# A change to a kernel

A Trainium2 kernel in Tile for eight cores. Each change is traced through the code before it is run; then its result is given, and at the end why.

## The inputs

From the reference program:

~~~python
kernel_name = 'mk_prb_d2_jaxref_r8_cb4391'
~~~

The reference program's inputs, by name, type and shape, before any split over the cores:

~~~text
L0_attn_x: bfloat16 [2, 1024, 128]
L0_attn_ln_w: bfloat16 [128]
L0_attn_ln_b: bfloat16 [128]
L0_attn_qkv_w: bfloat16 [384, 128]
L0_attn_qkv_b: bfloat16 [384]
L0_attn_out_w: bfloat16 [128, 128]
L0_attn_out_b: bfloat16 [128]
L0_ffn_gate_w: bfloat16 [128, 64]
L0_ffn_gate_b: bfloat16 [64]
L0_ffn_w1: bfloat16 [64, 128, 512]
L0_ffn_b1: bfloat16 [64, 512]
L0_ffn_w2: bfloat16 [64, 512, 128]
L0_ffn_b2: bfloat16 [64, 128]
L1_attn_W_rvk: bfloat16 [384, 128]
L1_attn_W_out: bfloat16 [128, 128]
L1_attn_time_decay: bfloat16 [128]
L1_attn_time_first: bfloat16 [128]
L1_ffn_Wg: bfloat16 [128, 8]
L1_ffn_W1: bfloat16 [8, 128, 256]
L1_ffn_b1: bfloat16 [8, 256]
L1_ffn_W2: bfloat16 [8, 256, 128]
L1_ffn_b2: bfloat16 [8, 128]
~~~

## The kernel

This version passes the check below. Parts that the changes do not touch are left out, as marked.

~~~python
import numpy as np
import ml_dtypes
import concourse.bass as bass
from concourse import mybir
F32 = mybir.dt.float32
BF = mybir.dt.bfloat16
I32 = mybir.dt.int32
AF = mybir.ActivationFunctionType
OP = mybir.AluOpType
AX = mybir.AxisListType
GROUPS = [list(range(8))]
LN2 = 0.6931471805599453
def input_shard_spec():
    e8 = ("core_a", "core_b", "hbm")
    return {
        "L0_ffn_w1": (e8, None, None),
        "L0_ffn_b1": (e8, None),
        "L0_ffn_w2": (e8, None, None),
        "L0_ffn_b2": (e8, None),
    }
def _consts():
    r = np.arange(128)
    ident = np.eye(128)
    us = (r[:, None] < r[None, :]).astype(np.float32)
    ones = np.ones((128, 128))
# ... lines 26 to 35 left out
    wt = wt.reshape(256, 128).astype(ml_dtypes.bfloat16)
    cf = np.zeros((128, 20 + 256), np.float32)
    for s in range(4):
        cf[:, s] = 16 * s + r // 8 - 128
    for e in range(8):
        cf[:, 4 + e] = r % 8 == e
    for v in range(8):
        cf[:, 12 + v] = (r // 8) % 8 == v
    cf[:, 20:] = np.arange(256)[None, :]
    c8 = np.zeros((128, 512 + 1024), np.float32)
    for e in range(8):
# ... lines 47 to 50 left out
    for me in range(8):
        for q in range(8):
            if q // 4 == me // 4 and q < me:
                ct[me, q] = (me - 1 - q) * 256
            else:
                ct[me, 8 + q] = -1.0e30
    return cb, cf, c8, ct, iota_c, wt
def kernel(tc, ins, outs):
    nc = tc.nc
    out = outs[0].rearrange("b n d -> (b n) d")
    xf = ins["L0_attn_x"].rearrange("b n d -> (b n) d")
    V, S, G, T = nc.vector, nc.scalar, nc.gpsimd, nc.tensor
    cb_np, cf_np, c8_np, ct_np, io_np, wt_np = _consts()
    d_cb = nc.inline_tensor(cb_np, "k_cb")
    scr = nc.dram_tensor("k_scr", [128, 2048], BF)
# ... lines 66 to 70 left out
    with tc.sbuf_pool(name="sb", bufs=1) as sb, \
            tc.sbuf_pool(name="wk", bufs=2) as wk, \
            tc.sbuf_pool(name="ep", bufs=3) as ep, \
            tc.psum_pool(name="pS", bufs=2) as pS, \
            tc.psum_pool(name="pO", bufs=1) as pO, \
            tc.psum_pool(name="pM", bufs=3) as pM:
        def st(shape, dt, name):
            return sb.tile(shape, dt, name=name)
        def ps1(shape=(128, 512), dt=F32):
            return pM.tile(list(shape), dt, name="m", tag="m")
        cols = [0.0]
        def MM(o, lhsT, rhs, **kw):
            n = 1
            for d in rhs.shape[1:]:
                n *= d
            cols[0] += n * lhsT.shape[0] / 128.0
            T.matmul(o, lhsT=lhsT, rhs=rhs, **kw)
        def ps2():
            return pS.tile([128, 1024], F32, name="S", tag="S")
        pid = nc.sync.partition_id()
        bat = pid // 4
        xs = st([128, 18, 128], BF, "xs")
        cb = st([128, 512], BF, "cb")
        S.dma_start(out=cb[:], in_=d_cb[:, :])
        qw = st([128, 3, 128], BF, "qw")
        S.dma_start(out=qw[:], in_=ins["L0_attn_qkv_w"].rearrange("(a p) d -> p a d", p=128))
        nc.sync.dma_start(out=xs[:, 0:8, :].rearrange("p (a j) d -> p a (j d)", j=2),
                          in_=xf[bass.ds(bat * 1024, 1024), :].rearrange("(a p j) d -> p a (j d)", p=128, j=2))
        nc.sync.dma_start(out=xs[:, 8:10, :], in_=xf[bass.ds(pid * 256, 256), :].rearrange("(p h) d -> p h d", h=2))
        nc.sync.dma_start(out=xs[:, 10:18, :].rearrange("p (a j) d -> p a (j d)", j=2),
                          in_=xf[bass.ds((1 - bat) * 1024, 1024), :].rearrange("(a p j) d -> p a (j d)", p=128, j=2))
        qbr = st([1, 384], BF, "qbr")
        S.dma_start(out=qbr[:], in_=ins["L0_attn_qkv_b"][:].unsqueeze(0))
        S.preload_act_table_set("natural_log_exp_and_others")
        lnw = st([128, 2], BF, "lnw")
        gw = st([128, 72], BF, "gw")
        qb = st([128, 1], BF, "qb")
        gbb = st([128, 72], BF, "gbb")
        cf = st([128, 276], F32, "cf")
        with nc.allow_non_contiguous_dma(reason="small parameter vectors"):
            G.dma_start(out=lnw[:, 0:1], in_=ins["L0_attn_ln_w"][:].unsqueeze(1))
            G.dma_start(out=lnw[:, 1:2], in_=ins["L0_attn_ln_b"][:].unsqueeze(1))
            G.dma_start(out=gw[:, 0:64], in_=ins["L0_ffn_gate_w"][:, :])
            G.dma_start(out=cf[:], in_=d_cf[:, :])
            nc.sync.dma_start(out=gw[:, 64:72], in_=ins["L0_ffn_gate_w"][:, bass.ds(pid * 8, 8)])
            nc.sync.dma_start(out=gbb[:, 64:72], in_=ins["L0_ffn_gate_b"][bass.ds(pid * 8, 8)].unsqueeze(0).to_broadcast([128, 8]))
            G.dma_start(out=gbb[:, 0:64], in_=ins["L0_ffn_gate_b"][:].unsqueeze(0).to_broadcast([128, 64]))
            G.dma_start(out=qb[:], in_=ins["L0_attn_qkv_b"][256:384].unsqueeze(1))
        wt = st([128, 128], BF, "wt")
        nc.sync.dma_start(out=wt[:], in_=d_wt[bass.ds(bat * 128, 128), :])
# ... lines 121 to 124 left out
        w1 = st([128, 8, 512], BF, "w1")
        nc.sync.dma_start(out=w1[:], in_=ins["L0_ffn_w1"].rearrange("e d h -> d e h"))
        w2 = st([128, 8, 4, 128], BF, "w2")
        nc.sync.dma_start(out=w2[:].rearrange("p e t d -> p e (t d)"),
                          in_=ins["L0_ffn_w2"].rearrange("e (p t) d -> p e (t d)", p=128))
        b1 = st([128, 512], BF, "b1")
        b2 = st([128, 128], BF, "b2")
        ow = st([128, 128], BF, "ow")
        nc.sync.dma_start(out=ow[:], in_=ins["L0_attn_out_w"][:, :])
        obb = st([128, 128], BF, "obb")
        nc.sync.dma_start(out=obb[:], in_=ins["L0_attn_out_b"][:].unsqueeze(0).to_broadcast([128, 128]))
        rw = st([128, 3, 128], BF, "rw")
        nc.sync.dma_start(out=rw[:], in_=ins["L1_attn_W_rvk"].rearrange("(a p) d -> p a d", p=128))
        row = st([128, 128], BF, "row")
        nc.sync.dma_start(out=row[:], in_=ins["L1_attn_W_out"][:, :])
        tdf = st([128, 2], BF, "tdf")
        with nc.allow_non_contiguous_dma(reason="small parameter vectors"):
            nc.sync.dma_start(out=tdf[:, 0:1], in_=ins["L1_attn_time_decay"][:].unsqueeze(1))
            nc.sync.dma_start(out=tdf[:, 1:2], in_=ins["L1_attn_time_first"][:].unsqueeze(1))
        wg = st([128, 8], BF, "wg")
        nc.sync.dma_start(out=wg[:], in_=ins["L1_ffn_Wg"][:, :])
        m1 = st([128, 8, 256], BF, "m1")
        nc.sync.dma_start(out=m1[:], in_=ins["L1_ffn_W1"].rearrange("e d h -> d e h"))
        m2 = st([128, 8, 2, 128], BF, "m2")
        nc.sync.dma_start(out=m2[:].rearrange("p e t d -> p e (t d)"),
                          in_=ins["L1_ffn_W2"].rearrange("e (p t) d -> p e (t d)", p=128))
        mb1 = st([128, 256], BF, "mb1")
        mb2 = st([128, 1024], BF, "mb2")
        ct = st([128, 16], F32, "ct")
        nc.sync.dma_start(out=ct[:], in_=d_ct[bass.ds(pid, 1), :].to_broadcast([128, 16]))
        ident = cb[:, 0:128]
        blk8 = cb[:, 128:256]
        us = cb[:, 256:384]
        ones = cb[:, 384:512]
        ind_e = c8[:, 0:512]
        sel8 = c8[:, 512:1536]
        epsc = st([128, 4], F32, "epsc")
        G.memset(epsc[:, 0:1], 1e-5)
        G.memset(epsc[:, 1:2], 1e-10)
        G.memset(epsc[:, 2:3], 8 * LN2)
        G.memset(epsc[:, 3:4], 1.0)
        zw = st([128, 1], BF, "zw")
        V.memset(zw[:], 0.0)
        def keep(o):
            MM(o[:, 0:256], lhsT=zw[:, 0:1].to_broadcast([128, 128]), rhs=ident[:, 0:1].to_broadcast([128, 256]), start=False, stop=False, skip_group_check=True)
        v32 = st([128, 8, 16, 32], BF, "v32")
        V.memset(v32[:], 0.0)
        V.memset(v32[:, :, :, 8:9], 1.0)
        def warm(n):
            t = ps1()
            for _ in range(n):
                T.matmul(t[:], lhsT=zw[:, 0:1].to_broadcast([128, 128]), rhs=zw[:, 0:1].to_broadcast([128, 512]), start=True, stop=True, skip_group_check=True)
        def stats(x_ap, n, name):
# ... lines 178 to 189 left out
            return mean, v
        def rstd(v, n, name, scale=1.0 / 128, eps=0):
            t = st([128, n], F32, name + "l")
            r = st([128, n], F32, name + "r")
            S.activation(t[:], v[:], AF.Ln, bias=epsc[:, eps:eps + 1], scale=scale)
            S.activation(r[:], t[:], AF.Exp, scale=-0.5)
            return r
        man = tc.manual_schedule(engines={mybir.EngineType.PE, mybir.EngineType.Activation, mybir.EngineType.DVE})
        man.__enter__()
        warm(5)
        pw = ps1([128, 1024], BF)
        for a in range(3):
# ... lines 202 to 215 left out
        def bn10(lo, hi):
            for i in range(lo, hi):
                V.bn_stats(s6a[:, i, :], xs[:, (i + 8) % 10, :])
        def stats10(lo, hi):
            z = slice(lo, hi)
            V.tensor_tensor(ad[:, z], s6a[:, z, 1], s6a[:, z, 4], op=OP.subtract)
            V.tensor_tensor(av[:, z], s6a[:, z, 2], s6a[:, z, 5], op=OP.add)
            V.scalar_tensor_tensor(ad[:, z], ad[:, z], 32.0, ad[:, z], op0=OP.mult, op1=OP.mult)
            V.tensor_tensor(av[:, z], av[:, z], ad[:, z], op=OP.add)
            V.tensor_tensor(am[:, z], s6a[:, z, 1], s6a[:, z, 4], op=OP.add)
            V.tensor_scalar(am[:, z], am[:, z], 0.5, None, op0=OP.mult)
        def rs10(lo, hi):
            z = slice(lo, hi)
            S.activation(al[:, z], av[:, z], AF.Ln, bias=epsc[:, 1:2], scale=(1 + 1e-5) / 128)
            S.activation(ar[:, z], al[:, z], AF.Exp, scale=-0.5)
        s6b = st([128, 8, 6], F32, "s6b")
        sm2 = st([128, 8], F32, "sm2")
        sv2 = st([128, 8], F32, "sv2")
        sd2 = st([128, 8], F32, "sd2")
        rl = st([128, 8], F32, "rl")
        r1b = st([128, 8], F32, "r1b")
        def bn8(lo, hi):
            for i in range(lo, hi):
                V.bn_stats(s6b[:, i, :], xs[:, 10 + i, :])
        def stats8():
            V.tensor_tensor(sd2[:], s6b[:, :, 1], s6b[:, :, 4], op=OP.subtract)
            V.tensor_tensor(sv2[:], s6b[:, :, 2], s6b[:, :, 5], op=OP.add)
            V.scalar_tensor_tensor(sd2[:], sd2[:], 32.0, sd2[:], op0=OP.mult, op1=OP.mult)
            V.tensor_tensor(sv2[:], sv2[:], sd2[:], op=OP.add)
            V.tensor_tensor(sm2[:], s6b[:, :, 1], s6b[:, :, 4], op=OP.add)
            V.tensor_scalar(sm2[:], sm2[:], 0.5, None, op0=OP.mult)
        xn2 = st([128, 10, 128], BF, "xn2")
        hT = st([128, 1280], BF, "hT")
        def h_t(lo, n, act):
            pt = pO.tile([128, 1024], BF, name="hq", tag="O") if act else ps1([128, 1024], BF)
            for i in range(n):
                T.transpose(pt[:, i * 128:(i + 1) * 128], xn2[:, lo + i, :], ident)
            if act:
                S.activation(hT[:, lo * 128:(lo + n) * 128], pt[:, 0:n * 128], AF.Identity, bias=lnwf[:, 1:2], scale=lnwf[:, 0:1])
            else:
                V.tensor_scalar(hT[:, lo * 128:(lo + n) * 128], pt[:, 0:n * 128], lnwf[:, 0:1], lnwf[:, 1:2], op0=OP.mult, op1=OP.add)
        def qk_bias(w, n, two):
            if two:
                t = ps2()
                u, ss = t[:, 0:n], t[:, 512:512 + n]
            elif n == 256:
                t = ps1()
                u, ss = t[:, 0:n], t[:, 256:256 + n]
            else:
                u, ss = ps1()[:], ps1()[:]
            T.matmul(u, lhsT=qbr[0:1, w * 128:(w + 1) * 128], rhs=ones[0:1, 0:1].to_broadcast([1, n]), start=True, stop=False)
            return u, ss
        def qk_norm(dst, w, src, n, name, uss):
            u, ss = uss
            T.matmul(u, lhsT=wqT[:, w, :], rhs=src, start=False, stop=True)
            sq = st([128, n], BF, name + "sq")
            S.activation(sq[:], u, AF.Square)
            yield
            T.matmul(ss, lhsT=blk8, rhs=sq[:], start=True, stop=True)
            lg = st([128, n], F32, name + "lg")
            S.activation(lg[:], ss, AF.Ln, scale=65536.0)
            rn = st([128, n], F32, name + "rn")
            S.activation(rn[:], lg[:], AF.Exp, scale=-0.5, bias=epsc[:, 2:3])
            V.scalar_tensor_tensor(dst, rn[:], 1e12, u, op0=OP.min, op1=OP.mult)
            yield
        qT = st([128, 256], BF, "qT")
        kT = st([128, 1024], BF, "kT")
# ... lines 283 to 286 left out
        def logits(i0):
            pl = lps[i0] = ps1()
            for i in range(4):
                MM(pl[:, i * 72:(i + 1) * 72], lhsT=xT[:, i0 + i, :], rhs=gch[:], start=True, stop=False)
                MM(pl[:, i * 72:(i + 1) * 72], lhsT=xT[:, i0 + i, :], rhs=gcl[:], start=False, stop=True)
        def lgraw(i0):
            S.copy(lgt[:, i0:i0 + 4, :].rearrange("p i e -> p (i e)"), lps[i0][:, 0:288])
        def r_all():
            S.activation(al[:], av[:], AF.Ln, bias=epsc[:, 0:1], scale=1.0 / 128)
            S.activation(r1[:], al[:], AF.Exp, scale=-0.5)
        def x_mm(k):
            pt = ps1([128, 1024], BF)
            for i in range(8):
                T.transpose(pt[:, i * 128:(i + 1) * 128], xs[:, slot[8 * k + i], :], ident)
            return pt
        def x_cp(pt, k, q, n):
            S.copy(xT[:, 8 * k + q:8 * k + q + n, :].rearrange("p a b -> p (a b)"), pt[:, q * 128:(q + n) * 128])
        def v_proj(k):
            pv = ps1()
            for i in range(4):
                T.matmul(pv[:, i * 128:(i + 1) * 128], lhsT=hT[:, (4 * k + i) * 128:(4 * k + i + 1) * 128], rhs=wqT[:, 2, :], start=True, stop=True)
            V.tensor_copy(v32[:, 4 * k:4 * k + 4, :, 0:8], pv[:].rearrange("p (i h d) -> p i h d", i=4, d=8))
        p0 = x_mm(0)
        x_cp(p0, 0, 0, 8)
        bn10(0, 4)
        stats10(0, 4)
        rs10(0, 4)
        bq = qk_bias(0, 256, True)
        bk = qk_bias(1, 256, True)
        pg = ps1()
        T.matmul(pg[:, 0:72], lhsT=ones, rhs=gw[:], start=True, stop=True)
        gc = st([128, 72], F32, "gc")
        gch = st([128, 72], BF, "gch")
        gcl = st([128, 72], BF, "gcl")
        def xn2_v(p):
            i = (p + 8) % 10
            V.tensor_scalar(xn2[:, i, :], xs[:, i, :], am[:, p:p + 1], ar[:, p:p + 1], op0=OP.subtract, op1=OP.mult)
        V.scalar_tensor_tensor(gc[:], pg[:, 0:72], -1.0 / 128, gw[:], op0=OP.mult, op1=OP.add)
        V.tensor_copy(gch[:], gc[:])
        V.tensor_tensor(gcl[:], gc[:], gch[:], op=OP.subtract)
        bn10(4, 6)
        for p in range(4):
            xn2_v(p)
        p1 = x_mm(1)
        x_cp(p1, 1, 0, 4)
        logits(0)
        h_t(8, 2, True)
        bn10(6, 8)
        h_t(0, 2, False)
        lgraw(0)
        x_cp(p1, 1, 4, 4)
        gq = qk_norm(qT[:], 0, hT[:, 1024:1280], 256, "q", bq)
        gk = qk_norm(kT[:, 0:256], 1, hT[:, 0:256], 256, "k0", bk)
        next(gq)
        next(gk)
        bn10(8, 10)
        stats10(4, 10)
        logits(4)
        logits(8)
        rs10(4, 10)
        for p in range(4, 8):
            xn2_v(p)
        next(gq)
        for v in range(4):
            V.tensor_scalar(qm[:, :, v, :], qT[:].rearrange("p (h t) -> p h t", h=2), cf[:, 12 + v:13 + v], 0.0, op0=OP.mult, op1=OP.add)
        for v in range(4, 8):
            G.tensor_scalar(qm[:, :, v, :], qT[:].rearrange("p (h t) -> p h t", h=2), cf[:, 12 + v:13 + v], 0.0, op0=OP.mult, op1=OP.add)
        next(gk)
        h_t(2, 4, False)
        kb = qk_bias(1, 512, False)
        lgraw(4)
        lgraw(8)
        r_all()
        bn8(0, 8)
        warm(3)
        def second_keys():
            g = qk_norm(kT[:, 256:768], 1, hT[:, 256:768], 512, "k1", kb)
            next(g)
            v_proj(0)
            stats8()
            yield
            logits(12)
            next(g)
            yield
            lgraw(12)
            S.activation(rl[:], sv2[:], AF.Ln, bias=epsc[:, 0:1], scale=1.0 / 128)
            S.activation(r1b[:], rl[:], AF.Exp, scale=-0.5)
            for p in (8, 9):
                xn2_v(p)
            yield
            h_t(6, 2, False)
            g = qk_norm(kT[:, 768:1024], 1, hT[:, 768:1024], 256, "k2", qk_bias(1, 256, False))
            next(g)
            S.activation(wd[:], tdf[:, 0:1], AF.Exp)
            yield
            next(g)
            v_proj(1)
            yield
        sr = st([128, 16], F32, "sr")
        nmr = st([128, 16], F32, "nmr")
        xn = st([128, 16, 128], BF, "xn")
        gbf = st([128, 72], F32, "gbf")
        wT = st([128, 5, 128], BF, "wT")
        owT, roT = wT[:, 0, :], wT[:, 4, :]
        obF = st([128, 128], F32, "obF")
        base = st([128, 2, 128], F32, "base")
        wd = st([128, 1], F32, "wd")
        uf = st([128, 1], F32, "uf")
        tw = st([128, 256], F32, "tw")
        wB = st([128, 256], F32, "wB")
        def routing():
            G.tensor_copy(sr[:, 0:8], r1[:, 2:10])
            G.tensor_copy(sr[:, 8:16], r1b[:])
            G.tensor_copy(gbf[:], gbb[:])
            for i0 in (0, 8):
                E = V if i0 else G
                E.tensor_tensor(lgt[:, i0:i0 + 8, :], lgt[:, i0:i0 + 8, :], sr[:, i0:i0 + 8].unsqueeze(2).to_broadcast([128, 8, 72]), op=OP.mult)
                E.tensor_tensor(lgt[:, i0:i0 + 8, :], lgt[:, i0:i0 + 8, :], gbf[:].unsqueeze(1).to_broadcast([128, 8, 72]), op=OP.add)
                for i in range(i0, i0 + 8):
                    V.max(t8[:, i, :], lgt[:, i, 0:64])
            G.tensor_tensor(nmr[:, 0:8], am[:, 2:10], r1[:, 2:10], op=OP.mult)
            G.tensor_tensor(nmr[:, 8:16], sm2[:], r1b[:], op=OP.mult)
            for z in (slice(0, 8), slice(8, 16)):
                G.tensor_scalar(nmr[:, z], nmr[:, z], -1.0, 0.0, op0=OP.mult, op1=OP.add)
            G.memset(b1[:], 0.0)
            nc.sync.dma_start(out=b1[0:8, :], in_=ins["L0_ffn_b1"][:, :])
            G.memset(b2[:], 0.0)
            nc.sync.dma_start(out=b2[0:8, :], in_=ins["L0_ffn_b2"][:, :])
            G.memset(mb1[:], 0.0)
            nc.sync.dma_start(out=mb1[0:8, :], in_=ins["L1_ffn_b1"][:, :])
            G.memset(mb2[:], 0.0)
            nc.sync.dma_start(out=mb2[0:1, :], in_=ins["L1_ffn_b2"].rearrange("e d -> (e d)").unsqueeze(0))
            G.tensor_scalar(wd[:], wd[:], -1.0, 0.0, op0=OP.mult, op1=OP.add)
            G.tensor_copy(uf[:], tdf[:, 1:2])
        def consts2():
            pw2 = ps1([128, 1024], BF)
            T.transpose(pw2[:, 0:128], ow[:], ident)
            for a in range(3):
                T.transpose(pw2[:, (1 + a) * 128:(2 + a) * 128], rw[:, a, :], ident)
            T.transpose(pw2[:, 512:640], row[:], ident)
            V.tensor_copy(wT[:].rearrange("p a b -> p (a b)"), pw2[:, 0:640])
            yield
            po = ps1()
            T.matmul(po[:, 0:128], lhsT=qb[:, 0:1].to_broadcast([128, 128]), rhs=owT, start=True, stop=True)
            V.tensor_tensor(obF[:], po[:, 0:128], obb[:], op=OP.add)
            for h in range(2):
                V.tensor_scalar(base[:, h, :], xs[:, 8 + h, :], am[:, h:h + 1], r1[:, h:h + 1], op0=OP.subtract, op1=OP.mult)
            V.tensor_tensor(base[:], base[:], xs[:, 8:10, :], op=OP.add)
            V.tensor_tensor(base[:], base[:], obF[:].unsqueeze(1).to_broadcast([128, 2, 128]), op=OP.add)
            V.tensor_scalar(tw[:], cf[:, 20:276], wd[:, 0:1], None, op0=OP.mult)
            V.tensor_scalar(wB[:], cf[:, 20:276], 0.0, wd[:, 0:1], op0=OP.mult, op1=OP.add)
        rcv = st([128, 8, 256], BF, "rcv")
        def moe():
            mk = st([128, 16, 8], BF, "mk")
            V.tensor_tensor(mk[:], lgt[:, :, 64:72], t8[:, :, 2:3].to_broadcast([128, 16, 8]), op=OP.is_ge)
            eg = st([128, 16, 11], F32, "eg")
            G.tensor_tensor(eg[:, :, 0:8], lgt[:, :, 64:72], t8[:, :, 0:1].to_broadcast([128, 16, 8]), op=OP.subtract)
            G.tensor_tensor(eg[:, :, 8:11], t8[:, :, 0:3], t8[:, :, 0:1].to_broadcast([128, 16, 3]), op=OP.subtract)
            yield 0
            mkp = mk[:].rearrange("p (k j) e -> p k j e", j=2)
            pt_ = ps1()
            MM(pt_[:, 0:128], lhsT=mk[:].rearrange("p i e -> p (i e)"), rhs=ones, start=True, stop=True)
            totB = st([128, 128], BF, "totB")
            V.tensor_copy(totB[:], pt_[:, 0:128])
            pp = ps1()
            pp4 = pp[:, 0:128].rearrange("p (k j e) -> p k j e", j=2, e=8)
            for j in range(2):
                MM(pp4, lhsT=us, rhs=mkp[:, :, j:j + 1, :].to_broadcast([128, 8, 2, 8]), start=(j == 0), stop=False, skip_group_check=True)
            MM(pp4[:, :, 1, :], lhsT=ident, rhs=mkp[:, :, 0, :], start=False, stop=False, skip_group_check=True)
            yield 0
            MM(pp[:, 0:128], lhsT=totB[:], rhs=wt[:], start=False, stop=True, skip_group_check=True)
            posm = st([128, 2, 8, 8], BF, "posm")
            for j in range(2):
# ... lines 460 to 463 left out
            P = st([128, 2, 8, 64, 8], BF, "P")
            it3 = iota_c[:].rearrange("p (c e) -> p c e", e=8)
            def pbuild(eng, j, k0, n):
                eng.tensor_tensor(P[:, j, k0:k0 + n, :, :], posm[:, j, k0:k0 + n, :].unsqueeze(2).to_broadcast([128, n, 64, 8]),
                                  it3.unsqueeze(1).to_broadcast([128, n, 64, 8]), op=OP.is_equal)
            pbuild(V, 0, 0, 2)
            pbuild(V, 1, 0, 2)
# ... lines 471 to 475 left out
            nc.sync.dma_start(out=scr[:, :].rearrange("(c e) (k t) -> (e k) c t", e=8, k=8),
                              in_=posT[:].rearrange("q p j -> q (p j)").unsqueeze(1).to_broadcast([64, 16, 256]))
            PB = st([128, 8, 256], BF, "PB")
            for hb in range(2):
                src0 = bat * 4 if hb == 0 else (1 - bat) * 4
                nc.sync.dma_start(out=PB[:, 4 * hb:4 * hb + 4, :].rearrange("p k t -> p (k t)"), in_=scr[:, bass.ds(src0 * 256, 1024)])
            for k0, n in ((2, 3), (5, 3)):
                for j in range(2):
                    pbuild(V, j, k0, n)
            yield 0
            pb = ps1()
            order = [(k, j) for k in range(8) for j in range(2)]
            for i, (k, j) in enumerate(order):
                MM(pb[:], lhsT=xn[:, 2 * k + j, :], rhs=P[:, j, k, :, :].rearrange("p c e -> p (c e)"), start=(i == 0), stop=(i == 15))
                if i % 2 == 1:
                    yield 0
            bufT = st([128, 64, 8], BF, "bufT")
            V.tensor_copy(bufT[:].rearrange("p c e -> p (c e)"), pb[:])
            S.activation(eg[:], eg[:], AF.Exp)
            gd = st([128, 16], F32, "gd")
            V.tensor_reduce(gd[:], eg[:, :, 8:11], axis=AX.X, op=OP.add)
            gdr = st([128, 16], F32, "gdr")
            V.reciprocal(gdr[:], gd[:])
            gt = st([128, 16, 8], BF, "gt")
            G.tensor_tensor(eg[:, :, 0:8], eg[:, :, 0:8], gdr[:].unsqueeze(2).to_broadcast([128, 16, 8]), op=OP.mult)
            G.tensor_tensor(gt[:], eg[:, :, 0:8], mk[:], op=OP.mult)
            yield 0
            for _ in consts2():
                yield 0
            hTs = st([128, 4, 64, 8], BF, "hTs")
            phs = []
            def ffn1(ht):
                ph = ps1()
                MM(ph[:], lhsT=b1[:, ht::4], rhs=ind_e, start=True, stop=False, skip_group_check=True)
                for e in range(8):
                    MM(ph[:, e::8], lhsT=w1[:, e, ht::4], rhs=bufT[:, :, e], start=False, stop=(e == 7), skip_group_check=True)
                phs.append(ph)
            def gelu(ht):
                S.activation(hTs[:, ht, :, :].rearrange("p c e -> p (c e)"), phs[ht][:], AF.Gelu)
            for ht in range(3):
                ffn1(ht)
                yield 0
            for ht in range(4):
                gelu(ht)
                if ht == 0:
                    ffn1(3)
            S.preload_act_table_set("natural_log_exp_and_others")
            for _ in range(12):
                keep(obuf[max(obuf)])
            PT = st([128, 4, 2048], BF, "PT")
            for s in range(4):
                V.tensor_scalar(PT[:, s, :], PB[:].rearrange("p k t -> p (k t)"), cf[:, s:s + 1], None, op0=OP.is_equal)
            pgs = ps1()
            for s in range(4):
                for i, (k, j) in enumerate(order):
                    MM(pgs[:, s * 8:(s + 1) * 8], lhsT=P[:, j, k, s * 16:(s + 1) * 16, :].rearrange("p c e -> p (c e)"),
                             rhs=gt[:, 2 * k + j, :], start=(i == 0), stop=(i == 15))
                if s == 1:
                    yield 0
            gsm = st([128, 4, 8], F32, "gsm")
            V.tensor_tensor(gsm[:], pgs[:, 0:32].rearrange("p (s e) -> p s e", e=8), cf[:, 4:12].unsqueeze(1).to_broadcast([128, 4, 8]), op=OP.mult)
            gsl = st([128, 4], F32, "gsl")
            V.tensor_reduce(gsl[:], gsm[:], axis=AX.X, op=OP.add)
            yield 0
            py = ps1()
            MM(py[:], lhsT=b2[:], rhs=ind_e, start=True, stop=False, skip_group_check=True)
            for e in range(8):
                for ht in range(4):
                    MM(py[:, e::8], lhsT=w2[:, e, ht, :], rhs=hTs[:, ht, :, e], start=False, stop=(e == 7 and ht == 3), skip_group_check=True)
                if e in (1, 3, 5):
                    yield 0
            yT = st([128, 512], BF, "yT")
            V.tensor_copy(yT[:], py[:])
            yield 0
            pyt = ps1([128, 1024], BF)
            for s in range(4):
                T.transpose(pyt[:, s * 128:(s + 1) * 128], yT[:, s * 128:(s + 1) * 128], ident)
            y = st([128, 4, 128], BF, "y")
            for s in range(4):
                V.tensor_scalar(y[:, s, :], pyt[:, s * 128:(s + 1) * 128], gsl[:, s:s + 1], None, op0=OP.mult)
            yield 0
            snd = st([128, 8, 256], BF, "snd")
            for k in range(4):
                pc = ps1()
                for i in range(4):
                    ti = 4 * k + i
                    for s in range(4):
                        MM(pc[:, i * 128:(i + 1) * 128], lhsT=PT[:, s, (ti // 2) * 256 + ti % 2:(ti // 2) * 256 + 256:2],
                                 rhs=y[:, s, :], start=(s == 0), stop=(s == 3))
                    if i % 2 == 1:
                        yield 0
                V.tensor_copy(snd[:, 2 * k:2 * k + 2, :].rearrange("p c f -> p (c f)"), pc[:])
            with tc.collective(replica_groups=GROUPS, shared_outs=[rcv[:]], sems=1) as cc:
# ... lines 569 to 580 left out
        SG = st([128, 256], F32, "SG")
        MR = st([128, 256], F32, "MR")
        x1m = st([128, 2, 128], F32, "x1m")
        xb = st([128, 2, 128], F32, "xb")
        def finish_attention(half):
            oh = wk.tile([128, 512], BF, name="oh")
            ol = wk.tile([128, 512], BF, name="ol")
            if half == 0:
                of = st([128, 512], F32, "of")
                S.copy(of[:], obuf[0][:])
                yield
                G.tensor_copy(oh[:], of[:])
                G.tensor_tensor(ol[:], of[:], oh[:], op=OP.subtract)
            else:
                V.tensor_copy(oh[:], obuf[1][:])
                V.tensor_tensor(ol[:], obuf[1][:], oh[:], op=OP.subtract)
            yield
            pq = ps1()
            for g in range(4):
                MM(pq[:, g * 128:(g + 1) * 128], lhsT=oh[:, g * 128:(g + 1) * 128], rhs=ident, start=True, stop=False)
                MM(pq[:, g * 128:(g + 1) * 128], lhsT=ol[:, g * 128:(g + 1) * 128], rhs=ident, start=False, stop=True)
            O3 = pq[:].rearrange("p (h d) -> p h d", d=32)
            rd = wk.tile([128, 16], F32, name="rd")
            V.reciprocal(rd[:], O3[:, :, 8])
            on = wk.tile([128, 128], BF, name="on")
            V.tensor_tensor(on[:].rearrange("p (h d) -> p h d", d=8), O3[:, :, 0:8], rd[:].unsqueeze(2).to_broadcast([128, 16, 8]), op=OP.mult)
            ok = wk.tile([128, 16], F32, name="ok")
            V.tensor_scalar(ok[:], O3[:, :, 8], 1e-20, None, op0=OP.is_ge)
            V.scalar_tensor_tensor(ok[:], O3[:, :, 8], 1e20, ok[:], op0=OP.is_le, op1=OP.mult)
            V.tensor_reduce(okc[:, half:half + 1], ok[:], axis=AX.X, op=OP.add)
            yield
            project(on, half)
            yield
        def project(on, half):
            pt = ps1([128, 1024], BF)
            T.transpose(pt[:, 0:128], on[:], ident)
            onT = wk.tile([128, 128], BF, name="onT")
            V.tensor_copy(onT[:], pt[:, 0:128])
            px = ps1()
            MM(px[:, 0:128], lhsT=onT[:], rhs=owT, start=True, stop=True)
            V.tensor_tensor(xb[:, half, :], px[:, 0:128], base[:, half, :], op=OP.add)
        okc = st([128, 2], F32, "okc")
        def true_max_attention():
            onA = [xn2[:, h, :] for h in range(2)]
            with tc.For_i(0, 8) as v:
                for half in range(2):
                    qd = xn2[:, 2 + half, :]
                    V.tensor_copy(qd, qm[:, half, bass.ds(v, 1), :].rearrange("p o t -> p (o t)"))
                    for gi in range(2):
# ... lines 630 to 633 left out
                        mx = wk.tile([128, 1], F32, name="mx")
                        V.tensor_reduce(mx[:], s_[:], axis=AX.X, op=OP.max)
                        V.tensor_scalar(mx[:], mx[:], -float(8 ** 0.5), None, op0=OP.mult)
                        ex = ep.tile([128, 1024], BF, name="E", tag="E")
                        S.activation(ex[:], s_[:], AF.Exp, bias=mx[:, 0:1], scale=float(8 ** 0.5))
                        pt = ps1([128, 1024], BF)
                        for j in range(8):
                            T.transpose(pt[:, j * 128:(j + 1) * 128], ex[:, j * 128:(j + 1) * 128], ident)
                        eT = ep.tile([128, 1024], BF, name="ET", tag="E")
# ... lines 643 to 647 left out
                        rz = wk.tile([128, 1], F32, name="rz")
                        V.reciprocal(rz[:], po[:, 8:9])
                        V.tensor_scalar(onA[half][:, bass.ds(v * 8 + 64 * gi, 8)], po[:, 0:8], rz[:, 0:1], None, op0=OP.mult)
            for half in range(2):
                project(onA[half], half)
        units = [(half, 2 * jj + j, gp) for half in range(2) for jj in range(4) for gp in range(2) for j in range(2)]
        stile, etile = {}, {}
        def a_s(u):
            half, j, gp = units[u]
            s_ = ps2()
            for gi in range(2):
                MM(s_[:, gi * 512:(gi + 1) * 512], lhsT=kT[64 * gi:64 * gi + 64, j * 128:(j + 1) * 128],
                   rhs=qm[64 * gi:64 * gi + 64, half, 4 * gp:4 * gp + 4, :].rearrange("p v t -> p (v t)"), start=True, stop=True)
            stile[u] = s_
        def a_exp(u):
            e_ = ep.tile([128, 2, 4, 128], BF, name="E", tag="E")
            S.activation(e_[:].rearrange("p g v t -> p (g v t)"), stile[u][:], AF.Exp, scale=float(8 ** 0.5))
            etile[u] = e_
        def a_pv(u):
            half, j, gp = units[u]
            if u % 16 == 0:
                obuf[half] = pO.tile([128, 512], F32, name="O", tag="O")
            for gi in range(2):
                g = 2 * gi + gp
                cols[0] += 128
                for v in range(4):
                    T.matmul(obuf[half][32 * v:32 * v + 32, g * 128:(g + 1) * 128], lhsT=v32[:, j, 4 * g + v, :], rhs=etile[u][:, gi, v, :],
                        start=(j == 0 and g == 0), stop=(j == 7), skip_group_check=True)
        obuf = {}
        steps = moe()
        sk = second_keys()
        fin0 = finish_attention(0)
        hold, live = 0, True
        a_s(0)
        for u in range(32):
            cols[0] = 0.0
            a_exp(u)
            if u < 31:
                a_s(u + 1)
            if u < 5:
                next(sk, None)
                if u == 3:
                    routing()
                    for i in range(16):
                        G.tensor_scalar(xn[:, i, :], xs[:, slot[i], :], sr[:, i:i + 1], nmr[:, i:i + 1], op0=OP.mult, op1=OP.add)
            if u == 18:
                a_pv(16)
            if u > 0 and u != 17:
                a_pv(u - 1)
            if u < 8:
                pass
            elif live and hold == 0:
                try:
                    hold = next(steps)
                except StopIteration:
                    live = False
            else:
                hold = max(0, hold - 1)
            if u in (17, 18, 25, 26, 27):
                next(fin0, None)
            if u > 0 and u != 17:
                while cols[0] < 1400:
                    keep(obuf[max(obuf)])
        a_pv(31)
        for _ in steps:
            pass
        for _ in finish_attention(1):
            pass
        okb = st([128, 1], BF, "okb")
        V.tensor_tensor(okb[:], okc[:, 0:1], okc[:, 1:2], op=OP.add)
        pk_ = ps1()
        T.matmul(pk_[0:1, 0:1], lhsT=okb[:], rhs=ones[:, 0:1], start=True, stop=True)
        oki = st([1, 1], I32, "oki")
        V.tensor_copy(oki[:], pk_[0:1, 0:1])
        warm(3)
        man.__exit__(None, None, None)
        n_ok = nc.values_load(oki[0:1, 0:1], min_val=0, max_val=4096)
        with tc.If(n_ok < 4096):
# ... lines 726 to 739 left out
        rs = st([128, 2], F32, "rs")
        S.activation(rs[:], mv[:, :, 1], AF.Ln, bias=epsc[:, 0:1])
        S.activation(rs[:], rs[:], AF.Exp, scale=-0.5)
        xh = st([128, 2, 128], BF, "xh")
        xw = st([128, 2, 128], F32, "xw")
# ... lines 745 to 747 left out
        V.scalar_tensor_tensor(nm[:], mv[:, :, 0], -1.0, rs[:], op0=OP.mult, op1=OP.mult)
        warm(4)
        pt = ps1([128, 1024], BF)
        for h in range(2):
# ... lines 752 to 760 left out
        T.matmul(k_, lhsT=wT[:, 3, :], rhs=xnT[:], start=True, stop=True)
        T.matmul(r_, lhsT=wT[:, 1, :], rhs=xnT[:], start=True, stop=True)
        T.matmul(v_, lhsT=wT[:, 2, :], rhs=xnT[:], start=True, stop=True)
        hm = st([128, 2, 8, 256], BF, "hm")
        pzs = []
        def zmm(i):
            q, t = i // 2, i % 2
            pz = ps1()
            T.matmul(pz[:], lhsT=mb1[:, t::2], rhs=sel8.rearrange("k (e t) -> k e t", e=8)[:, 2 * q:2 * q + 2, 0:1].to_broadcast([128, 2, 256]), start=True, stop=False, skip_group_check=True)
            for e in range(2):
                T.matmul(pz[:, e * 256:(e + 1) * 256], lhsT=m1[:, 2 * q + e, t::2], rhs=xnT[:], start=False, stop=(e == 1), skip_group_check=True)
            pzs.append(pz)
        def zrelu(i, dve=False):
            q, t = i // 2, i % 2
            dst = hm[:, t, 2 * q:2 * q + 2, :].rearrange("p e t -> p (e t)")
            if dve:
                V.tensor_scalar(dst, pzs[i][:], 0.0, None, op0=OP.max)
            else:
                S.activation(dst, pzs[i][:], AF.Relu)
        ea = st([128, 4, 256], F32, "ea")
# ... lines 781 to 810 left out
        TM = st([128, 256], F32, "TM")
        G.tensor_tensor(TM[:], tw[:], M0[:], op=OP.subtract)
        ptl = pO.tile([128, 1024], BF, name="ptl", tag="O")
# ... lines 814 to 821 left out
        plg = pO.tile([128, 512], F32, name="plg", tag="O")
# ... lines 823 to 852 left out
        def second(q, h):
            pm = ps1()
            T.matmul(pm[:], lhsT=ones, rhs=mb2[:, q * 512:(q + 1) * 512], start=True, stop=False, skip_group_check=True)
            for e in range(4):
                for t in range(2):
                    T.matmul(pm[:, e * 128:(e + 1) * 128], lhsT=hm[:, t, 4 * q + e, h::2], rhs=m2[:, 4 * q + e, t, :],
                             start=False, stop=(e == 3 and t == 1), skip_group_check=True)
            pms[q, h] = pm
        pms, prods = {}, {}
        def acc(q, h):
            pr = st([128, 4, 128], BF, "pr%d%d" % (q, h))
            V.tensor_tensor(pr[:], pms[q, h][:].rearrange("p (e d) -> p e d", d=128),
                            ge[:, h, 4 * q:4 * q + 4].unsqueeze(2).to_broadcast([128, 4, 128]), op=OP.mult)
            prods[q, h] = pr
        def summ(q, h):
            for e in range(4):
                T.matmul(pf[:, h * 512:h * 512 + 128], lhsT=ident, rhs=prods[q, h][:, e, :], start=(q == 0 and e == 0), stop=False)
# ... lines 870 to 921 left out
~~~

## The check

Each version is built for the chip and then run in the instruction-level simulator with its race detector on. The run must end, and the outputs must be finite and agree with the reference within bounds. A version can fail by a data race, a semaphore race, a deadlock, NaN or inf, wrong values, a read of memory that it has not written, or a refusal by the build. The simulator fills memory that was never written with NaN and refuses most reads of bytes that still belong to an earlier tile. Tile gives a tile its slot at its first write; tiles of one tag take their slots in the order in which the code first writes them, while other ready work may be reordered; a deadlock over slots is found when the kernel is built.

## Change 1, to the kernel above

~~~diff
--- before.py
+++ after.py
@@ -99,8 +99,9 @@
         nc.sync.dma_start(out=xs[:, 8:10, :], in_=xf[bass.ds(pid * 256, 256), :].rearrange("(p h) d -> p h d", h=2))
         nc.sync.dma_start(out=xs[:, 10:18, :].rearrange("p (a j) d -> p a (j d)", j=2),
                           in_=xf[bass.ds((1 - bat) * 1024, 1024), :].rearrange("(a p j) d -> p a (j d)", p=128, j=2))
-        qbr = st([1, 384], BF, "qbr")
-        S.dma_start(out=qbr[:], in_=ins["L0_attn_qkv_b"][:].unsqueeze(0))
+        qbr = st([128, 384], BF, "qbr")
+        V.memset(qbr[:], 0.0)
+        S.dma_start(out=qbr[0:1, :], in_=ins["L0_attn_qkv_b"][:].unsqueeze(0))
         S.preload_act_table_set("natural_log_exp_and_others")
         lnw = st([128, 2], BF, "lnw")
         gw = st([128, 72], BF, "gw")
@@ -263,7 +264,7 @@
                 u, ss = t[:, 0:n], t[:, 256:256 + n]
             else:
                 u, ss = ps1()[:], ps1()[:]
-            T.matmul(u, lhsT=qbr[0:1, w * 128:(w + 1) * 128], rhs=ones[0:1, 0:1].to_broadcast([1, n]), start=True, stop=False)
+            T.matmul(u, lhsT=qbr[:, w * 128:(w + 1) * 128], rhs=ones[:, 0:1].to_broadcast([128, n]), start=True, stop=False)
             return u, ss
         def qk_norm(dst, w, src, n, name, uss):
             u, ss = uss
@@ -306,6 +307,11 @@
             for i in range(4):
                 T.matmul(pv[:, i * 128:(i + 1) * 128], lhsT=hT[:, (4 * k + i) * 128:(4 * k + i + 1) * 128], rhs=wqT[:, 2, :], start=True, stop=True)
             V.tensor_copy(v32[:, 4 * k:4 * k + 4, :, 0:8], pv[:].rearrange("p (i h d) -> p i h d", i=4, d=8))
+        fz = [pO.tile([128, 512], F32, name="fz", tag="O")]
+        def fill(n):
+            for _ in range(n):
+                T.matmul(fz[0][:, 0:128], lhsT=zw[:, 0:1].to_broadcast([128, 128]), rhs=zw[:, 0:1].to_broadcast([128, 128]), start=True, stop=True, skip_group_check=True)
+        fill(3)
         p0 = x_mm(0)
         x_cp(p0, 0, 0, 8)
         bn10(0, 4)
@@ -329,12 +335,16 @@
             xn2_v(p)
         p1 = x_mm(1)
         x_cp(p1, 1, 0, 4)
+        fill(3)
         logits(0)
+        fill(2)
         h_t(8, 2, True)
         bn10(6, 8)
         h_t(0, 2, False)
         lgraw(0)
         x_cp(p1, 1, 4, 4)
+        fz[0] = pO.tile([128, 512], F32, name="fz", tag="O")
+        fill(2)
         gq = qk_norm(qT[:], 0, hT[:, 1024:1280], 256, "q", bq)
         gk = qk_norm(kT[:, 0:256], 1, hT[:, 0:256], 256, "k0", bk)
         next(gq)
@@ -343,7 +353,10 @@
         stats10(4, 10)
         logits(4)
         logits(8)
+        fill(3)
+        bn8(0, 2)
         rs10(4, 10)
+        lgraw(4)
         for p in range(4, 8):
             xn2_v(p)
         next(gq)
@@ -354,23 +367,22 @@
         next(gk)
         h_t(2, 4, False)
         kb = qk_bias(1, 512, False)
-        lgraw(4)
         lgraw(8)
         r_all()
-        bn8(0, 8)
-        warm(3)
+        bn8(2, 8)
+        stats8()
+        fill(6)
         def second_keys():
+            S.activation(rl[:], sv2[:], AF.Ln, bias=epsc[:, 0:1], scale=1.0 / 128)
+            S.activation(r1b[:], rl[:], AF.Exp, scale=-0.5)
             g = qk_norm(kT[:, 256:768], 1, hT[:, 256:768], 512, "k1", kb)
             next(g)
             v_proj(0)
-            stats8()
             yield
             logits(12)
             next(g)
-            yield
             lgraw(12)
-            S.activation(rl[:], sv2[:], AF.Ln, bias=epsc[:, 0:1], scale=1.0 / 128)
-            S.activation(r1b[:], rl[:], AF.Exp, scale=-0.5)
+            yield
             for p in (8, 9):
                 xn2_v(p)
             yield
@@ -499,6 +511,20 @@
             gt = st([128, 16, 8], BF, "gt")
             G.tensor_tensor(eg[:, :, 0:8], eg[:, :, 0:8], gdr[:].unsqueeze(2).to_broadcast([128, 16, 8]), op=OP.mult)
             G.tensor_tensor(gt[:], eg[:, :, 0:8], mk[:], op=OP.mult)
+            PT = st([128, 4, 2048], BF, "PT")
+            for s in range(4):
+                V.tensor_scalar(PT[:, s, :], PB[:].rearrange("p k t -> p (k t)"), cf[:, s:s + 1], None, op0=OP.is_equal)
+            pgs = ps1()
+            for s in range(4):
+                for i, (k, j) in enumerate(order):
+                    MM(pgs[:, s * 8:(s + 1) * 8], lhsT=P[:, j, k, s * 16:(s + 1) * 16, :].rearrange("p c e -> p (c e)"),
+                             rhs=gt[:, 2 * k + j, :], start=(i == 0), stop=(i == 15))
+                if s == 1:
+                    yield 0
+            gsm = st([128, 4, 8], F32, "gsm")
+            V.tensor_tensor(gsm[:], pgs[:, 0:32].rearrange("p (s e) -> p s e", e=8), cf[:, 4:12].unsqueeze(1).to_broadcast([128, 4, 8]), op=OP.mult)
+            gsl = st([128, 4], F32, "gsl")
+            V.tensor_reduce(gsl[:], gsm[:], axis=AX.X, op=OP.add)
             yield 0
             for _ in consts2():
                 yield 0
@@ -515,35 +541,20 @@
             for ht in range(3):
                 ffn1(ht)
                 yield 0
-            for ht in range(4):
+            for ht in range(3):
                 gelu(ht)
-                if ht == 0:
-                    ffn1(3)
+            for _ in range(6):
+                keep(obuf[max(obuf)])
+            ffn1(3)
+            gelu(3)
             S.preload_act_table_set("natural_log_exp_and_others")
-            for _ in range(12):
+            for _ in range(2):
                 keep(obuf[max(obuf)])
-            PT = st([128, 4, 2048], BF, "PT")
-            for s in range(4):
-                V.tensor_scalar(PT[:, s, :], PB[:].rearrange("p k t -> p (k t)"), cf[:, s:s + 1], None, op0=OP.is_equal)
-            pgs = ps1()
-            for s in range(4):
-                for i, (k, j) in enumerate(order):
-                    MM(pgs[:, s * 8:(s + 1) * 8], lhsT=P[:, j, k, s * 16:(s + 1) * 16, :].rearrange("p c e -> p (c e)"),
-                             rhs=gt[:, 2 * k + j, :], start=(i == 0), stop=(i == 15))
-                if s == 1:
-                    yield 0
-            gsm = st([128, 4, 8], F32, "gsm")
-            V.tensor_tensor(gsm[:], pgs[:, 0:32].rearrange("p (s e) -> p s e", e=8), cf[:, 4:12].unsqueeze(1).to_broadcast([128, 4, 8]), op=OP.mult)
-            gsl = st([128, 4], F32, "gsl")
-            V.tensor_reduce(gsl[:], gsm[:], axis=AX.X, op=OP.add)
-            yield 0
             py = ps1()
             MM(py[:], lhsT=b2[:], rhs=ind_e, start=True, stop=False, skip_group_check=True)
-            for e in range(8):
-                for ht in range(4):
+            for ht in range(4):
+                for e in range(8):
                     MM(py[:, e::8], lhsT=w2[:, e, ht, :], rhs=hTs[:, ht, :, e], start=False, stop=(e == 7 and ht == 3), skip_group_check=True)
-                if e in (1, 3, 5):
-                    yield 0
             yT = st([128, 512], BF, "yT")
             V.tensor_copy(yT[:], py[:])
             yield 0
@@ -686,15 +697,16 @@
                 a_s(u + 1)
             if u < 5:
                 next(sk, None)
-                if u == 3:
+                if u == 1:
                     routing()
+                    next(steps)
                     for i in range(16):
                         G.tensor_scalar(xn[:, i, :], xs[:, slot[i], :], sr[:, i:i + 1], nmr[:, i:i + 1], op0=OP.mult, op1=OP.add)
             if u == 18:
                 a_pv(16)
             if u > 0 and u != 17:
                 a_pv(u - 1)
-            if u < 8:
+            if u < 5:
                 pass
             elif live and hold == 0:
                 try:
@@ -706,7 +718,7 @@
             if u in (17, 18, 25, 26, 27):
                 next(fin0, None)
             if u > 0 and u != 17:
-                while cols[0] < 1400:
+                while cols[0] < (1400 if u < 5 else 1050):
                     keep(obuf[max(obuf)])
         a_pv(31)
         for _ in steps:
~~~

### Trace

1. The hunks, in order.
 - `qbr` grows from `[1, 384]` to `[128, 384]` BF, with a `V.memset` and a DMA into row 0.
 - `qk_bias` contracts over 128 rows, using `ones[:, 0:1]`.
 - `fz` is a new tile in `pO`, tag "O", with `fill(n)`; there are fills before `x_mm(0)` and around `logits(0)`.
 - A second `fz` follows the first `h_t(..., True)`, with more fills.
 - `lgraw(4)`, `bn8` and `stats8` move earlier; `warm(3)` becomes `fill(6)`.
 - In `second_keys`, the `rl`/`r1b` activations move to the first segment and `lgraw(12)` to the second.
 - In `moe`, `PT`, `pgs`, `gsm` and `gsl` move ahead of `consts2`. The gelu/`ffn1(3)` order changes, and the `py` loops swap with their yields removed.
 - In the main loop, `routing()` moves from u == 3 to u == 1 with a `next(steps)`, `moe` resumes at u = 5 instead of 8, and the keep threshold changes.

2. `qbr`. `V.memset(qbr[:], 0.0)` precedes `S.dma_start(out=qbr[0:1, :], ...)` in the code on the same tile, so Tile orders the overlapping writes. Rows 1..127 are 0 and `ones` is a column of 1.0, so the sum over 128 rows equals row 0. The shapes [128,128] and [128,n] contract to [128,n], with n = 256 or 512 within a bank. Growth is 0 per partition, since an allocation reserves its bytes on all 128 partitions anyway.

3. `fz` in a pool with bufs=1. The tag "O" writers run in this order: `fz` (fills 3, 3, 2), `hq` in `h_t(8, 2, True)`, the second `fz` (fills 2, 3, 6), then `obuf[0]` at `a_pv(0)` in trip u = 1. Is any older tile used after its successor is written? The last first-`fz` fill precedes `h_t(8, 2, True)`. `hq` is last read by the `AF.Identity` activation inside `h_t`, before the second `fz` is made. `fill(6)` precedes trip 0. So every release lies earlier in code order, and `zw` is memset well before `fill`. This closes.

4. Early `lgraw(4)`, `bn8` and `stats8`. `lgraw(4)` reads `lps[4]`, set by `logits(4)` just before. `bn8(0, 2)` and `bn8(2, 8)` together cover all eight `s6b` rows before `stats8()` reads them. `rl`'s activation in the first segment of `second_keys` reads `sv2`, written by `stats8()`. All these sources are written.

5. `second_keys` by trips after the change. `if u < 5: next(sk, None)` gives one segment per trip:
 - u = 0: `rl`, `r1b`, the k1 square, `v_proj(0)`.
 - u = 1: `logits(12)`, the rest of k1, `lgraw(12)`.
 - u = 2: `xn2_v(8)` and `xn2_v(9)`.
 - u = 3: `h_t(6, 2, False)`, k2, and `S.activation(wd[:], tdf[:, 0:1], AF.Exp)`.
 - u = 4: the rest of k2, `v_proj(1)`.

6. `routing()` now runs at u = 1, after segment 2. Are its inputs present?
 - `r1` comes from `r_all()` before the loop; `r1b` from segment 1; `sm2` from `stats8()`.
 - `lgt[:, 12:16, :]` comes from `lgraw(12)` in segment 2. The rest was copied before the loop.
 - `gbb`, `am` and `tdf` have earlier producers.
 - `wd` is both read and written: `G.tensor_scalar(wd[:], wd[:], -1.0, 0.0, op0=OP.mult, op1=OP.add)`.

7. Who writes `wd` before that? It is declared by `wd = st([128, 1], F32, "wd")`, a fresh tile in the bufs=1 pool, after the definition of `second_keys`. Its printed writers are the `AF.Exp` activation of segment 4 (u = 3) and the negation itself. No left-out line between the declaration and the u = 1 call writes `wd` by then, and the omitted `moe` lines come after its first yield. At u = 1 the negation therefore reads 128 fp32 values that nothing has written.

8. Is this also so before the change? There `routing()` ran at u = 3 after `next(sk, None)`. The old segments ended at `v_proj(0)`/`stats8`, at `next(g)` after `logits(12)`, at `xn2_v`, and at the `wd` activation, which is the fourth. So at u = 3 the exponential was traced first and the negation second. The move by two trips reverses them.

9. Could Tile restore the order? Tile derives dependencies from the order of accesses in the code. With the negation traced first, the later `AF.Exp` becomes a write that must follow the GpSimd access. The sequence is thus unwritten read, write of the product, then overwrite with +exp(tdf). The read is certain on every schedule.

10. Consequence if that read were tolerated: `consts2` at about u = 17 computes `tw` and `wB` from `wd`, which now holds +exp rather than -exp. Both would carry the opposite sign, a finite error later on, not the first fault.

11. `next(steps)` at u = 1 runs `mk` and `eg` only, up to the first `yield 0`. `t8` for all 16 tiles is written by `V.max` in `routing()` just before. This closes.

12. `moe` timing. With the printed yields: u = 5 does `totB` and `pp`, u = 6 `P` and `PB`, u = 7 to 14 the `pb` pairs. Then u = 15 is `PT` and half of `pgs`, u = 16 the rest, u = 17 and 18 `consts2` and `ffn1(0)`, u = 19 and 20 `ffn1(1)` and `ffn1(2)`, u = 21 the gelus. The hidden lines in `moe` could add yields. `finish_attention` takes its `ps1` slot at u = 25, so three `phs` tiles held over u = 20 do not meet it in this count.

13. `ffn1(3)` needs a fourth "m" slot. `gelu(0)` is now traced before it, so `phs[0]` has its last reader earlier and the slot returns. The keeps between write zero products into `obuf[1]`, created at u = 18; that adds nothing. The `py` loop swap keeps `start` on the full-bank `b2` matmul and `stop` on (e 7, ht 3), the last one issued. The Trainium skill's PSUM page says matmuls without the first flag add where the bit is set, so the order of e and ht does not alter the sum's terms.

14. `PT` and `pgs` earlier read `PB`, `P` and `gt`, all traced before them; `gt` is the GpSimd product a few lines above. This closes.

15. Weighing: slots, PSUM groups and the reordered `moe` hold as far as printed. The one certain fault is the GpSimd negation of `wd` at u = 1, two trips ahead of its only producer. The forecast is a read of never-written memory, with the sign error of `tw` and `wB` behind it.

Verdict before the run: it reads memory that it has not written, or goes out of bounds (chance of passing: 3 in 100).

### Result

The version read memory that it had not written, or went out of bounds.

~~~text
concourse.bass_interp.WorkerFailure: Worker process crashed during simulation: 1 (exit code 1), 2 (exit code 1), 3 (exit code 1), 4 (exit code 1), 5 (exit code 1), 6 (exit code 1), 7 (exit code 1), 8 (exit code 1)
Worker 1 raised RuntimeError: Attempt to read data for sbuf tensor wd_403 (id: 75) accessed memory that's uninitialized
(The other workers' errors are in this exception's `raised`, and on stderr.)
~~~

## Trying a fix

Step 7 found this: `wd_403` is the tile `wd`, and worker 1's uninitialized read is its negation in `routing()` at u == 1, ahead of the `AF.Exp` at u = 3. The exponential has to be traced first, so it moves into the segment of `second_keys` run at u = 1.

~~~diff
--- before.py
+++ after.py
@@ -383,4 +383,5 @@
             next(g)
             lgraw(12)
+            S.activation(wd[:], tdf[:, 0:1], AF.Exp)
             yield
             for p in (8, 9):
@@ -390,5 +391,4 @@
             g = qk_norm(kT[:, 768:1024], 1, hT[:, 768:1024], 256, "k2", qk_bias(1, 256, False))
             next(g)
-            S.activation(wd[:], tdf[:, 0:1], AF.Exp)
             yield
             next(g)
~~~

`next(sk, None)` precedes `routing()` in trip 1, so `wd` is written, then negated, and `tw` and `wB` get the intended sign. `tdf` is loaded before the loop. No tile, slot or yield is added. The other printed inputs of `routing()` have earlier writers. The remaining risk is a second fault behind the first, in the reordered `moe` or its left-out lines, such as a slot deadlock. Chance of passing: 86 in 100.

The patched version passed the check.

The pass confirms that the early read of `wd` was what stopped the run and that no second fault behind it fails the check; the patched version was not run on a chip. The patch cures the fault and keeps the move of `routing()`. Moving the negation to just behind the exponential in the fourth segment would also do.

## Why change 1 failed

Tile orders dependent accesses as the code has them, so an in-place update has to stand behind its producer in traced order. Before the change, nothing but the shared trip protected these lines: `next(sk, None)` had issued the exponential just ahead of `routing()` in u = 3.

A chip would be harmed (not run): the stale product is overwritten, but `wd` ends as +exp instead of -exp, so `tw` and `wB` get the wrong sign.

The trace in hindsight. Steps 5 to 9 decided it. Step 10 is only rough in "`consts2` at about u = 17 computes `tw` and `wB`". Those lines follow the `yield` in `consts2`; on step 12's own count, they run at u = 18. Step 13 misleads with its "now" in "`gelu(0)` is now traced before it": the order holds, but it is not new, since the old loop already ran `gelu(0)` and then `ffn1(3)`.

The patched version lacks step 10's sign error, since the negation follows the exponential. Its pass also clears the `fz` slots, the regrouped `moe` and the `py` loop swap in the simulator, as the patch alters none of them. Step 12 rested on left-out lines of `moe`, and said so.

To carry over. When a call is moved to an earlier trip of a loop that steps generators, list each tile it reads and count which generator segment writes it. An in-place update such as the negation of `wd` needs its producer earlier in code order.
